# A change to a kernel

A Trainium2 kernel in raw Bass. Each change is traced through the code before it is run; then its result is given, and at the end why.

## The inputs

The reference program's inputs, by name, type and shape:

~~~text
x: float32 [12500, 64]
src: int32 [400000]
dst: int32 [400000]
edge_attr_64: float32 [400000, 64]
edge_type_8: int32 [400000]
node_type_4: int32 [12500]
L0_gnn_W1: float32 [128, 64]
L0_gnn_b1: float32 [64]
L0_gnn_W2: float32 [64, 64]
L0_gnn_b2: float32 [64]
L1_gnn_u: float32 [128, 64]
L1_gnn_W1: float32 [192, 64]
L1_gnn_b1: float32 [64]
L1_gnn_W2: float32 [64, 64]
L1_gnn_b2: float32 [64]
L2_gnn_W_gc: float32 [64, 3]
L2_gnn_b_gc: float32 [1, 3]
L2_gnn_W_lin: float32 [64, 64]
L2_gnn_b_lin: float32 [64]
L3_gnn_Wk: float32 [4, 64, 64]
L3_gnn_Wq: float32 [4, 64, 64]
L3_gnn_Wv: float32 [4, 64, 64]
L3_gnn_Wa: float32 [4, 64, 64]
L3_gnn_rel_att: float32 [4, 8, 16, 16]
L3_gnn_rel_msg: float32 [4, 8, 16, 16]
L3_gnn_rel_pri: float32 [4, 8]
~~~

## The kernel

This version passes the check below. Parts that the changes do not touch are left out, as marked.

~~~python
from contextlib import ExitStack
import concourse.bass as bass
from concourse import mybir
P = 128
SUB = 5
KS = 5
COLS = SUB * KS
F = 64
NB = 7
H, HD, ET, NTY = 4, 16, 8, 4
HR = HD + 1
ROW3 = H * (HR + 1)
AGW = F + 1
KEY = F + 2
# ... lines 15 to 22 left out
I32 = mybir.dt.int32
# ... lines 24 to 31 left out
def rows(table, index):
    return bass.IndirectOffsetOnAxis(ap=index, axis=0)
class Link:
    def __init__(self, eng, sem, base):
        self.eng, self.sem, self.base, self.n = eng, sem, base, 0
    def __call__(self, ins):
        ins.then_inc(self.sem, 1)
        self.n += 1
        self.eng.wait_ge(self.sem, self.base + self.n)
def gnn_program(nc, x, src, dst, attr, etype, ntype, w, out):
    N, E = x.shape[0], src.shape[0]
    J = E // P
    CL = J // SUB
    T = J // COLS
    NG = T * KS
# ... lines 47 to 51 left out
    assert E == P * SUB * CL and T * KS == CL and T % 2 == 1 and NT % NB == 0 and NBAT % 2 == 0 and NBAT >= 4
    NPAIR = T * PER
# ... lines 54 to 57 left out
    perm_d = scratch("perm", (E, KEY))
# ... lines 59 to 70 left out
    with ExitStack() as ctx, ExitStack() as ctx_a, ExitStack() as ctx_e, ExitStack() as ctx_b, ExitStack() as ctx_p, ExitStack() as ctx_0, ExitStack() as ctx_1, ExitStack() as ctx_2:
        def sb(name, shape, dt=F32, stack=ctx):
            return stack.enter_context(nc.sbuf_tensor(name, shape, dt))
        def sem(name):
            return ctx.enter_context(nc.semaphore(name))
# ... lines 76 to 79 left out
        src_i = sb("src_i", [P, SUB, CL + KS], I32)
        t_idx = sb("t_idx", [P, SUB, CL + KS], I32)
        cont = sb("cont", [P, SUB, CL + KS])
        first_i = sb("first_i", [P, SUB], I32)
# ... lines 84 to 88 left out
        iota_i = sb("iota_i", [P, P], I32)
        iota_bf = sb("iota_bf", [P, P], BF16)
        up_bf = sb("up_bf", [P, P], BF16)
        lo_bf = sb("lo_bf", [P, P], BF16)
        marks = sb("marks", [P, 20])
        eps_c = sb("eps_c", [P, 1])
        far_c = sb("far_c", [P, 1])
        deg = sb("deg", [P, NT])
        dmask = sb("dmask", [P, NT])
        rdeg = sb("rdeg", [P, NT])
        start_x = sb("start_x", [P, NT], I32)
        end_x = sb("end_x", [P, NT], I32)
        before_i = sb("before_i", [P, SUB], I32)
        head_x = sb("head_x", [P, SUB], I32)
        joined_x = sb("joined_x", [P, SUB], I32)
        head_n = sb("head_n", [P, SUB])
        apart = sb("apart", [P, SUB])
        dr = sb("dr", [P, NT])
        fj = sb("fj", [P, NC])
        fjp = sb("fjp", [P, NC])
        nt_i = sb("nt_i", [P, NT], I32)
        nmask = sb("nmask", [P, NTY, NT + 1])
        w_ab = sb("w_ab", [F, 2, F])
        b1_0 = sb("b1_0", [P, F])
        b2_0 = sb("b2_0", [P, F])
        w2_0 = sb("w2_0", [P, 2, F])
        w1_1 = sb("w1_1", [P, F])
        w1u_1 = sb("w1u_1", [F, F])
        u_col = sb("u_col", [F, 1])
        b1_1 = sb("b1_1", [F, 1])
        c_1 = sb("c_1", [F, 1])
        w2_1 = sb("w2_1", [F + 1, F])
        w_2 = sb("w_2", [F, F + 3])
        bgc = sb("bgc", [P, 3])
        blin = sb("blin", [P, F])
        w_kvq = sb("w_kvq", [P, NTY // 2, 3 * F])
        w_a3 = sb("w_a3", [F, NTY, F])
        w_rel = sb("w_rel", [P, ET, F])
        pri = sb("pri", [F, H, ET])
        cnt = sb("cnt", [P, NT])
        lo_of = sb("lo_of", [P, NPAIR])
        pair_i = sb("pair_i", [1, 2, NPAIR], I32)
        A = ctx_a
        s_hb = sb("s_hb", [P, SUB, CL + KS], BF16, A)
        d_hi = sb("d_hi", [P, SUB, CL + KS], U8, A)
        d_lo = sb("d_lo", [P, SUB, CL + KS], U8, A)
        zeros = sb("zeros", [P, COLS * F], F32, A)
        at = [sb(f"at{i}", [P, SUB, KS, KEY], F32, A) for i in range(2)]
        st_sh = [sb(f"st_sh{i}", [P, SUB, KS], BF16, A) for i in range(2)]
# ... lines 138 to 143 stand in the diff
        ends = sb("ends", [P, 4, NT], F32, A)
        ends_i = sb("ends_i", [P, NT], I32, A)
        jj = sb("jj", [P, NPAIR], I32, A)
        endT = sb("endT", [NT, 1], F32, A)
        words = side[:].rearrange("p t f -> p (t f)")
        dst_i = words[:, NT * F // 2:NT * F // 2 + SUB * CL].bitcast(I32).rearrange("p (s i) -> p s i", s=SUB)
        same = words[:, NT * F // 4:NT * F // 4 + SUB * CL // 4 + 1].bitcast(U8)[:, 0:SUB * CL].rearrange(
            "p (s i) -> p s i", s=SUB)
        C = ctx_p
        part_i = sb("part_i", [P, SUB, CL], I32, C)
        of_hi = [sb(f"of_hi{i}", [P, CHUNK, HIS], BF16, C) for i in range(2)]
        of_lo = [sb(f"of_lo{i}", [P, CHUNK, LOS], BF16, C) for i in range(2)]
        own_c = sb("own_c", [GRP * HIS, GRP], F32, C)
        own_h = sb("own_h", [GRP * HIS, HIS], F32, C)
        joint = sb("joint", [GRP * HIS, SUB, GRP, LOS], F32, C)
        by_lo = sb("by_lo", [GRP * HIS, SUB, LOS], F32, C)
        by_h = sb("by_h", [GRP * HIS, SUB, HIS * LOS], F32, C)
        C.close()
        joins_i = sb("joins_i", [1, 2, NC], I32, A)
        joins = sb("joins", [1, 2, NC], F32, A)
        rat = sb("rat", [F, ET, F], F32, A)
        xst = sb("xst", [P, NB, F], F32, A)
        bst = [sb(f"bst{i}", [P, NB, F], F32, A) for i in range(2)]
        xTs = [sb(f"xTs{i}", [F, NB, P], F32, A) for i in range(2)]
        oh_s = [sb(f"oh_s{i}", [P, SUB, NT], BF16, A) for i in range(2)]
        oh_lo = [sb(f"oh_lo{i}", [P, SUB, P], BF16, A) for i in range(2)]
        oh_hi = [sb(f"oh_hi{i}", [P, SUB, NT], BF16, A) for i in range(2)]
        prod = [sb(f"prod{i}", [P, SUB, NT], F32, A) for i in range(2)]
        past = sb("past", [NT, NPAIR], F32, A)
        nwork = sb("nwork", [P, 8, NT], F32, A)
        nwork_i = sb("nwork_i", [P, NT], I32, A)
        A.close()
        gi = [sb(f"gi{i}", [P, SUB, KS], I32) for i in range(2)]
        ct = [sb(f"ct{i}", [P, SUB, KS]) for i in range(2)]
        pn = [sb(f"pn{i}", [P, SUB, KS]) for i in range(2)]
        cur = sb("cur", [P, SUB, F])
        zst = sb("zst", [P, SUB, ROW3])
        ar = sb("ar", [P, SUB, H])
        mp = sb("mp", [P, SUB, H])
        dm = [sb(f"dm{i}", [P, 2, SUB, H]) for i in range(2)]
        al = [sb(f"al{i}", [P, SUB, H]) for i in range(2)]
        first_rows = sb("first_rows", [P, SUB, F])
        tails = sb("tails", [P, SUB, 2, H * HR])
        heads = sb("heads", [P, SUB, ROW3])
        hw = sb("hw", [P, 3, SUB, H])
        hc = sb("hc", [P, SUB, H * HR])
        sm = sb("sm", [P, 8, NB])
        s4 = sb("s4", [P, 6, NB, H])
        EDG = ctx_e
        gat = sb("gat", [P, KS, SUB, 2 * F], F32, EDG)
        edge0 = [sb(f"edge0{i}", [P, SUB, KS, F], F32, EDG) for i in range(2)]
        run_sb = [sb(f"run_sb{i}", [P, SUB, KS * ROW3], F32, EDG) for i in range(2)]
        p1 = sb("p1", [P, SUB, F], F32, EDG)
        ub = [sb(f"ub{i}", [P, SUB, F], F32, EDG) for i in range(2)]
        hT = [sb(f"hT{i}", [P, 3, P], F32, EDG) for i in range(2)]
        blk = [sb(f"blk{i}", [P, SUB, KEY], F32, EDG) for i in range(PER)]
        ohb = [sb(f"ohb{i}", [P, SUB, P], F32, ctx_b) for i in range(2)]
        ctx_b.close()
        pr = sb("pr", [P, SUB, F], F32, EDG)
        wm = [sb(f"wm{i}", [P, SUB, H, HR], F32, EDG) for i in range(2)]
        ta = sb("ta", [P, SUB, H, HR], F32, EDG)
        EDG.close()
        r1 = sb("r1", [P, NT, ROW3])
        ya = [sb(f"ya{i}", [P, NB, F]) for i in range(3)]
        yb = [sb(f"yb{i}", [P, NB, F]) for i in range(3)]
        sq = sb("sq", [P, NB, F])
        cT = sb("cT", [P, NB, P])
        N0 = ctx_0
        tailT = sb("tailT", [P, 2, NC], F32, N0)
        fullT = sb("fullT", [P, 2, NC], F32, N0)
        carT = sb("carT", [P, 2, NC + 1], F32, N0)
        N0.close()
        N1 = ctx_1
        comb = [sb(f"comb{i}", [P, NB, 2 * F], F32, N1) for i in range(3)]
        hTn = sb("hTn", [F + 1, NB, P], F32, N1)
        N1.close()
        N2 = ctx_2
        xm = [sb(f"xm{i}", [P, NB, NTY, F], F32, N2) for i in range(2)]
        xmT = [sb(f"xmT{i}", [P, NTY // 2, P], F32, N2) for i in range(2)]
        kvT = [sb(f"kvT{i}", [P, P], F32, N2) for i in range(2)]
        trow = [sb(f"trow{i}", [P, ET, 2 * F], F32, N2) for i in range(2)]
        N2.close()
        sel = sb("sel", [P, NB, NTY, F])
        src_in = sem("sources_in")
        ids_in, w_in, x_in, oob_in = sem("ids_in"), sem("w_in"), sem("x_in"), sem("joins_in")
        pre, prep_m, wprep2, prep_x = sem("pre"), sem("prep_m"), sem("wprep2"), sem("parts_done")
# ... lines 230 to 235 stand in the diff
        a_st, a_col, a_cnt, a_sum, a_base, a_init, a_oh, a_od, a_pos, a_prod, a_adv, a_red, a_idx, a_hist, a_pre, a_done = [
            sem("a_" + n) for n in ("staged", "key_column", "counted", "totals", "base", "start", "onehot", "onehot_dst",
                                    "ranks", "prod", "advance", "hist_step", "index", "hist", "prefix", "indices")]
        a_tab, a_end, a_ctm = sem("a_pair_tables"), sem("a_ends"), sem("a_count_sums")
        a_ld = [sem(f"a_ld{i}") for i in range(2)]
        a_sc = [sem(f"a_scat{i}") for i in range(2)]
        p_ld = [sem(f"p_block{i}") for i in range(PER)]
        p_oh, p_mm, p_ac, p_zero = [sem("p_" + n) for n in ("onehot", "sums", "added", "zeroed")]
        fr, fr_w, scat = sem("first_rows_in"), sem("first_rows_out"), sem("starts_scattered")
        b_p1, b_a, b_s, b_u, b_tr, b_h, b_msg, b_st = [
            sem("b_" + n) for n in ("open", "side", "run", "sum", "tr", "relu", "msg", "staged")]
        c_t1, c_s, c_st = sem("c_keep"), sem("c_run"), sem("c_staged")
        d_q, d_pr, d_ar, d_mp, d_m, d_dm, d_ex, d_wm, d_ta, d_acc, d_st = [
            sem("d_" + n) for n in ("side", "prod", "score", "open", "max", "diff", "exp", "wmsg",
                                    "decay", "acc", "staged")]
        g_in = [sem(f"gat_in{i}") for i in range(KS)]
        e_in = [sem(f"side_in{i}") for i in range(2)]
        r_out = [sem(f"run_out{i}") for i in range(2)]
        k_tl, k_tr, k_ev, k_fu, k_tb, k_row, k_in, k_fix, k_sc = [
            sem("k_" + n) for n in ("tails", "tr", "ev", "full", "trback", "rows", "heads_in", "heads_out", "scan")]
        prv = sem("before_in")
        n_r = [sem(f"n_rows{b}") for b in range(NBAT)]
        n_use, n_v, n_s, n_rt, n_m, n_ev = [{c: sem(f"n{c}_{n}") for c in "123"} for n in
                                            ("used", "dve", "squares", "root", "pe", "act")]
        n_out = {c: sem(f"n{c}_out") for c in "12"}
        tp1, tp2, tp4, tq = sem("t_xT"), sem("t_proj"), sem("t_prod"), sem("t_queries")
        ta1, ta2, ta3, tv = sem("t_xT_sb"), sem("t_kvT_sb"), sem("t_rows"), sem("t_masked")
        t_o = [sem(f"t_out{i}") for i in range(2)]
        ch_pre, ch_k = sem("ch_pre"), sem("ch_k")
        ch_n = {c: sem(f"ch_n{c}") for c in "123"}
        o_out = sem("out_written")
        def run_view(tp, width):
            return run_sb[tp][:, :, 0:KS * width].rearrange("p s (k f) -> p s k f", f=width)
        ZR = 10
        SPREAD = [[0], [1], [2, 3], [4], [5]]
        def tiles_of(tp):
            return (T + 1 - tp) // 2
        def sides(n, t, tp):
            return 16 * n * tiles_of(tp) + t * 8 + (16 if tp == 0 else 8)
        def gathered(eng, n, t, k):
            eng.wait_ge(g_in[k], (n * T + t) * (16 * SUB) + 16 * SUB)
        def scattered(eng, t, tp):
            eng.wait_ge(a_sc[tp], t * (8 * COLS) - (0 if tp == 0 else 8 * COLS))
        def all_scattered(eng):
            for tp in range(2):
                eng.wait_ge(a_sc[tp], 16 * COLS * ((T + 1 - tp) // 2))
# ... lines 282 to 295 left out
        def with_products(eng, body, products):
# ... lines 297 to 299 left out
            for first, last, more in ((2, NBAT - 1, True), (NBAT, T - 2, False)):
# ... lines 301 to 305 left out
            body(T - 1, 0, False)
        def each_iteration(eng, body):
            body(0, 0, True)
            with loop(eng, 1, T - 1, 2) as t:
# ... lines 310 to 337 left out
        def _(sp):
# ... lines 339 to 348 left out
            with nc.allow_non_contiguous_dma("small index rows"):
# ... lines 350 to 354 left out
            def load_attr(t, tp, first):
                if not first:
                    scattered(sp, t, tp)
                for s in range(SUB):
                    sp.dma_start(at[tp][:, s, :, 0:F], chains(attr)[:, s, bass.ds(t * (KS * F), KS * F)].rearrange(
# ... lines 360 to 363 left out
            with nc.allow_non_contiguous_dma("weights and small index rows"):
# ... lines 365 to 377 left out
            with loop(sp, NBAT + 2, T - 1, 2) as t:
                load_attr(t, 0, False)
                load_attr(t + 1, 1, False)
            load_attr(T - 1, 0, False)
            def first_out(n):
                sp.wait_ge(fr, 16 * SUB * (n + 1))
                sp.dma_start(chains(starts_d)[:, :, 0:F], first_rows[:]).then_inc(fr_w, 16)
                sp.wait_ge(fr_w, 16 * (n + 1))
            sp.wait_ge(scat, 16 * NT)
            first_out(0)
            blocks_d = perm_d.rearrange("(b p s) f -> p b s f", p=P, s=SUB)
            def load_block(j, i):
                at_block = sp.value_load(pair_i[0:1, 0, bass.ds(j, 1)], min_val=0, max_val=CL - 1)
                sp.dma_start(blk[i][:].unsqueeze(1), blocks_d[:, bass.ds(at_block, 1)]).then_inc(p_ld[i], 16)
            def edge_io(c, side_done, run_done, run_d, width, with_side):
                def load(t, tp):
                    sp.dma_start(edge0[tp][:].rearrange("p s k f -> p s (k f)"),
                                 chains(starts_d)[:, :, bass.ds(t * (KS * F), KS * F)]).then_inc(e_in[tp], 16)
                def store(t, tp):
                    sp.dma_start(chains(run_d)[:, :, bass.ds(t * (KS * width), KS * width)],
                                 run_view(tp, width).rearrange("p s k f -> p s (k f)")).then_inc(r_out[tp], 16)
                def body(t, tp):
                    if c == "b":
                        for i in range(PER):
                            sp.wait_ge(p_mm, t * PER + (i - PER + 1))
                            load_block(t * PER + i, i)
                    if with_side:
                        sp.wait_ge(side_done, t * KS)
                        load(t + 1, 1 - tp)
                    sp.wait_ge(run_done, t * KS)
                    store(t - 1, 1 - tp)
                if with_side:
                    load(0, 0)
                    load(1, 1)
                if c == "b":
                    for i in range(PER):
                        load_block(i, i)
                with loop(sp, 1, T - 3, 2) as t:
                    body(t, 1)
                    body(t + 1, 0)
                body(T - 2, 1)
                if c == "b":
                    for i in range(PER):
                        sp.wait_ge(p_mm, (T - 1) * PER + (i - PER + 1))
                        load_block((T - 1) * PER + i, i)
                sp.wait_ge(run_done, (T - 1) * KS)
                store(T - 2, 1)
                sp.wait_ge(run_done, T * KS)
                store(T - 1, 0)
# ... lines 427 to 433 stand in the diff
            all_scattered(sp)
            edge_io("b", b_a, b_s, run0, F, True)
            def table_out(c, b, table):
                sp.wait_ge(n_use[c], b + 1)
                sp.dma_start(node_tiles(table)[:, bass.ds(b * NB, NB), :], x_sb[:, bass.ds(b * NB, NB), :]
                             ).then_inc(n_out[c], 16)
            with loop(sp, 0, NBAT) as b:
                table_out("1", b, tab_x2)
            edge_io("c", None, c_s, run2, F, False)
            t_rows = tab_t.rearrange("(t p e) f -> p t (e f)", p=P, e=ET)
            with loop(sp, 0, NBAT - 1, 2) as b0:
                for j in range(2 * NB):
                    n = b0 * NB + j
                    sp.wait_ge(ta3, n * 2 + 4)
                    sp.dma_start(t_rows[:, bass.ds(n, 1), :], trow[j % 2][:].rearrange("p e f -> p (e f)").unsqueeze(1)
                                 ).then_inc(t_o[j % 2], 16)
                    if j % NB == NB - 1:
                        b = b0 + j // NB
                        sp.wait_ge(tq, b + 1)
                        sp.dma_start(node_tiles(tab_q)[:, bass.ds(b * NB, NB), :], side[:, bass.ds(b * NB, NB), :]
                                     ).then_inc(n_out["2"], 16)
            sp.wait_ge(scat, 2 * 16 * NT)
            first_out(1)
            edge_io("d", d_q, d_acc, run3, ROW3, True)
            for b in range(NBAT):
                sp.wait_ge(n_use["3"], b + 1)
                n = NB - (b == NBAT - 1)
                sp.dma_start(node_tiles(out[0:N - LAST, :])[:, b * NB:b * NB + n, :], x_sb[:, b * NB:b * NB + n, :]
                             ).then_inc(o_out, 16)
            sp.dma_start(out[N - LAST:N, :], x_sb[0:LAST, NT - 1, :]).then_inc(o_out, 16)
            sp.wait_ge(o_out, 16 * (NBAT + 1))
        @block.gpsimd
        def _(pool):
            pool.memset(ident[:], 0.0).then_inc(cst_p, 1)
            pool.memset(upper[:], 1.0).then_inc(cst_p, 1)
            pool.iota(head_x[:], [[CL, SUB]], base=-1, channel_multiplier=SUB * CL).then_inc(cst_p, 1)
            pool.iota(iota_i[:], [[1, P]], base=0, channel_multiplier=0).then_inc(cst_p, 1)
            pool.iota(jj[:], [[1, NPAIR]], base=0, channel_multiplier=0).then_inc(cst_p, 1)
            pool.wait_ge(cst_p, 5)
            pool.affine_select(out=ident[:], in_=ident[:], compare_op=ALU.not_equal, fill=1.0, base=0,
                               pattern=[[-1, P]], channel_multiplier=1).then_inc(cst_p, 1)
            pool.affine_select(out=upper[:], in_=upper[:], compare_op=ALU.is_ge, fill=0.0, base=-1,
                               pattern=[[1, P]], channel_multiplier=-1).then_inc(cst_p, 1)
            pool.memset(own_c[:], 1.0).then_inc(cst_c, 1)
            pool.memset(own_h[:], 0.0).then_inc(cst_c, 1)
            pool.wait_ge(cst_c, 2)
            pool.affine_select(out=own_c[:], in_=own_c[:], compare_op=ALU.is_ge, fill=0.0, base=0,
                               pattern=[[-HIS, GRP]], channel_multiplier=1).then_inc(cst_c, 1)
            pool.wait_ge(cst_c, 3)
            pool.affine_select(out=own_c[:], in_=own_c[:], compare_op=ALU.is_ge, fill=0.0, base=HIS - 1,
                               pattern=[[HIS, GRP]], channel_multiplier=-1).then_inc(cst_c, 1)
            for c in range(GRP):
                pool.wait_ge(cst_c, 4 + c)
                pool.affine_select(out=own_h[:], in_=own_h[:], compare_op=ALU.not_equal, fill=1.0, base=-HIS * c,
                                   pattern=[[-1, HIS]], channel_multiplier=1).then_inc(cst_c, 1)
# ... lines 489 to 501 stand in the diff
                pool.wait_ge(table_ready, ready)
                for i in range(SUB):
                    pool.indirect_dma_start(first_rows[:, i, :], None, table, rows(table, first_i[:, i:i + 1])
                                            ).then_inc(fr, 16)
            def to_starts(t):
                pool.indirect_dma_start(starts_d, rows(starts_d, start_x[:, t:t + 1]), side[:, t, :], None,
                                        bounds_check=E - 1, oob_is_err=False).then_inc(scat, 16)
            pool.wait_ge(l_ao, 16)
            pool.wait_ge(a_done, 1)
            pool.wait_ge(e0_z, 16 * T)
            first_of_chains(tab_a, l_ao, 16)
            for t in range(NT):
                to_starts(t)
            for i in range(2):
                pool.wait_ge(l_out[i], 16 + 8 * NBAT)
            def tensor_steps(t, k):
                opened = [i for step in SPREAD[:(k + 2) % KS + 1] for i in step]
                pool.wait_ge(b_msg, t * KS + (k - 3))
                pool.wait_ge(p_mm, t * PER + len(opened) - (PER if k < 3 else 0))
            def gathers(c, table, width, staged, per, used):
                def body(t, tp, first):
                    pool.wait_ge(staged, (t + 1) * per)
                    pool.nop(nofuse=True)
                    for k in range(KS):
                        if c == "b" and not first:
                            tensor_steps(t, k)
                        if c == "d" and not first:
                            pool.wait_ge(d_acc, t * KS + (k - 2))
                        if not first:
                            pool.wait_ge(used, t * KS + (k - 1 if c == "c" else k - KS + 1))
                            pool.nop(nofuse=True)
                        for s in range(SUB):
                            pool.indirect_dma_start(gat[:, k, s, 0:width], None, table,
                                                    rows(table, gi[tp][:, s, k:k + 1])).then_inc(g_in[k], 16)
                each_iteration(pool, body)
            def node_rows(run_d, width, n):
                for tp in range(2):
                    pool.wait_ge(r_out[tp], 16 + 16 * (n + 1) * tiles_of(tp))
                for s in range(SUB):
                    pool.indirect_dma_start(heads[:, s, 0:width], None, run_d, rows(run_d, head_x[:, s:s + 1])
                                            ).then_inc(k_in, 16)
                pool.wait_ge(k_row, n + 1)
                for s in range(SUB):
                    pool.indirect_dma_start(run_d, rows(run_d, joined_x[:, s:s + 1]), heads[:, s, 0:width], None,
                                            bounds_check=E - 1, oob_is_err=False).then_inc(k_fix, 16)
                pool.wait_ge(k_fix, 16 * SUB * (n + 1))
                for t in range(NT):
                    pool.indirect_dma_start(r1[:, t, 0:width], None, run_d, rows(run_d, end_x[:, t:t + 1])
                                            ).then_inc(n_r[t // NB], 16)
            gathers("b", tab_b, F, b_st, 2, b_u)
            node_rows(run0, F, 0)
            pool.wait_ge(n_out["1"], 16 * NBAT)
            gathers("c", tab_x2, F, c_st, 2, c_s)
            node_rows(run2, F, 1)
            pool.wait_ge(fr_w, 16)
            for tp in range(2):
                pool.wait_ge(e_in[tp], 16 * tiles_of(tp))
            for b in range(NBAT):
                pool.wait_ge(tq, b + 1)
                for t in range(b * NB, (b + 1) * NB):
                    to_starts(t)
            first_of_chains(tab_q, n_out["2"], 16 * NBAT)
            for i in range(2):
                pool.wait_ge(t_o[i], 16 + 8 * NT)
            gathers("d", tab_t, 2 * F, d_st, 2, d_wm)
            node_rows(run3, ROW3, 2)
        @block.scalar
        def _(act):
            act.wait_ge(zeroed, ZR)
            def stage_x(b):
                act.activation(xst[:], x_sb[:, bass.ds(b * NB, NB), :], ACT.Copy).then_inc(l_st, 1)
            def products(b, i):
                act.wait_ge(l_tr, b + 1)
                stage_x(b + 1)
                act.activation(xTs[i][:, 0:4, :], pair[0][0:F, 0:512].rearrange("p (c n) -> p c n", c=4),
                               ACT.Copy).then_inc(l_ev, 1)
                act.activation(xTs[i][:, 4:NB, :], pair[0][0:F, 512:512 + (NB - 4) * P]
                               .rearrange("p (c n) -> p c n", n=P), ACT.Copy).then_inc(l_ev, 1)
                act.wait_ge(l_mm, b + 1)
                act.wait_ge(l_out[i], b * 8 + (16 if i == 0 else 8))
                act.activation(bst[i][:], pair[1][:, 0:NB * P].rearrange("p (c n) -> p c n", n=P)[:, :, F:2 * F],
                               ACT.Copy).then_inc(l_b, 1)
            def stage_a(t, tp):
                cs = bass.ds(t * KS, KS)
                act.activation(st_sh[tp][:], s_hb[:, :, cs], ACT.Copy).then_inc(a_st, 1)
                act.activation(st_dh[tp][:], d_hi[:, :, cs], ACT.Copy).then_inc(a_st, 1)
                act.activation(st_dl[tp][:], d_lo[:, :, cs], ACT.Copy).then_inc(a_st, 1)
            def key_column(t, tp):
                act.activation(at[tp][:, :, :, AGW], src_i[:, :, bass.ds(t * KS, KS)], ACT.Copy).then_inc(a_col, 1)
# ... lines 591 to 608 stand in the diff
                act.activation(gi[tp][:], index[:, :, cs], ACT.Copy).then_inc(st, 1)
                if not with_pen:
                    act.activation(ct[tp][:], cont[:, :, cs], ACT.Copy).then_inc(st, 1)
                else:
                    act.activation(pn[tp][:], cont[:, :, cs], ACT.Copy, bias=-FAR, scale=FAR).then_inc(st, 1)
            act.wait_ge(a_done, 1)
            stage("b", b_st, src_i, 0, 0, True)
            def phase_b(t, tp, first):
                for k in range(KS):
                    n = t * KS + k
                    act.wait_ge(b_tr, n + 1)
                    if not (first and k < 2):
                        act.wait_ge(b_msg, n - 1)
                    q = (tp + k) % 2
                    act.activation(hT[q][:, 0:2, :], bank[q][:, 0:256].rearrange("p (c n) -> p c n", c=2),
                                   ACT.Relu).then_inc(b_h, 1)
                    act.activation(hT[q][0:F, 2, :], bank[q][0:F, 256:384], ACT.Relu).then_inc(b_h, 1)
                    if k == 2:
                        if not first:
                            act.wait_ge(b_s, t * KS)
                        stage("b", b_st, src_i, t + 1, 1 - tp, True)
            each_iteration(act, phase_b)
            def root(c, n, lane):
                act.wait_ge(n_s[c], n + 1)
                act.activation(sm[:, lane + 2, :], sm[:, lane + 1, :], ACT.Sqrt, bias=eps_c[:, 0:1], scale=1.0 / F
                               ).then_inc(n_rt[c], 1)
            def node_columns(c, m):
                for i, n, source in ((0, 4, 0), (4, NB - 4, 512)):
                    act.activation(cT[0:m, i:i + n, :], pair[0][0:m, source:source + n * P].rearrange(
                        "p (c n) -> p c n", c=n), ACT.Copy).then_inc(n_ev[c], 1)
            def hidden1(b):
                act.wait_ge(n_m["1"], hidden_made(b))
                for i, n, source in ((0, 4, 0), (4, NB - 4, 512)):
                    act.activation(hTn[0:F, i:i + n, :], pair[1][0:F, source:source + n * P].rearrange(
                        "p (c n) -> p c n", c=n), ACT.Relu, bias=c_1[:, 0:1]).then_inc(n_ev["1"], 1)
            def columns1(b):
                act.wait_ge(n_m["1"], columns_made(b))
                node_columns("1", P)
            def update1(b):
                act.wait_ge(n_m["1"], update_made(b))
                if b >= 3:
                    act.wait_ge(n_use["1"], b - 2)
                act.activation(yb[b % 3][:], bank[0][:, 0:NB * F].rearrange("p (c f) -> p c f", c=NB), ACT.Relu
                               ).then_inc(n_ev["1"], 1)
            root("1", 0, 0)
            columns1(0)
# ... lines 655 to 676 left out
            def evac_xm(n):
                act.wait_ge(tp1, n + 1)
                act.activation(xmT[n % 2][:], bank[0][:, n % 2 * 256:n % 2 * 256 + 256].rearrange("p (a n) -> p a n", a=2),
                               ACT.Copy).then_inc(ta1, 1)
            def evac_kv(n):
                act.wait_ge(tp2, n + 1)
                act.activation(kvT[n % 2][:], bank[1][:, n % 2 * P:n % 2 * P + P], ACT.Copy).then_inc(ta2, 1)
            def evac_rows(n):
                for hb in range(2):
# ... lines 686 to 688 left out
                    act.activation(trow[n % 2][:, :, hb * F:(hb + 1) * F],
                                   pair[1][:, 512 * hb:512 * hb + 512].rearrange("p (e f) -> p e f", e=ET),
                                   ACT.Copy).then_inc(ta3, 1)
# ... lines 692 to 726 left out
            def columns3(b):
                act.wait_ge(n_m["3"], b * 2 + 1)
                for i, n in ((0, 4), (4, NB - 4)):
                    act.activation(cT[0:F, i:i + n, :], bank[i // 4][0:F, 0:n * P].rearrange("p (c n) -> p c n", c=n),
                                   ACT.Copy).then_inc(n_ev["3"], 1)
# ... lines 732 to 737 left out
        def _(pe):
            def transposes(dst_pair, source, m):
                pe.nop(nofuse=True)
# ... lines 741 to 764 left out
            def products(b, i):
                if isinstance(b, int) and b == 0:
# ... lines 767 to 818 left out
            def rows_T(t, tp, k, early):
# ... lines 820 to 824 left out
                pe.nop(nofuse=True)
# ... lines 826 to 859 left out
            messages(T - 1, 0, KS - 1, False)
# ... lines 861 to 904 left out
            def xm_T(n):
# ... lines 906 to 908 left out
                pe.nop(nofuse=True)
# ... lines 910 to 926 left out
            def typed_rows(n):
                pe.wait_ge(ta2, n + 1)
                pe.wait_ge(ta3, n * 2 + 2)
                pe.nop(nofuse=True)
# ... lines 931 to 952 left out
            for b in range(NBAT):
                pe.wait_ge(n_v["3"], b + 1)
                pe.nop(nofuse=True)
# ... lines 956 to 967 left out
        def _(v):
# ... lines 969 to 989 left out
            for i in range(2):
                v.memset(at[i][:, :, :, F:F + 1], 1.0).then_inc(pre, 1)
# ... lines 992 to 1069 left out
                    TS(nmask[:, ty, 0:NT], nt_i[:], float(ty), None, ALU.is_equal).then_inc(wprep2, 1)
                token().then_inc(wprep, 2)
                v.wait_ge(oob_in, 32)
                link(TT(joins[0:1, 0, 1:NC], joins_i[0:1, 0, 1:NC], joins_i[0:1, 1, 0:NC - 1], ALU.is_equal))
                link(TT(joins[0:1, 1, :], joins_i[0:1, 0, :], joins_i[0:1, 1, :], ALU.is_equal))
                link(TT(joins[0:1, 0, :], joins[0:1, 0, :], joins[0:1, 1, :], ALU.mult))
                token().then_inc(wprep, 1)
                v.wait_ge(prep_m, 3)
                TT(w_rel[0:F, :, 0:F].rearrange("p e (h d) -> p e h d", h=H),
                   bank[0][0:F, :].rearrange("p (e h d) -> p e h d", e=ET, h=H),
                   spread(pri[:].rearrange("p h e -> p e h"), HD), ALU.mult).then_inc(wprep, 1)
                TT(c_1[:], bank[1][0:F, 0:1], b1_1[:], ALU.add).then_inc(wprep2, 1)
                link(v.tensor_copy(fj[:], pair[0][:, 0:NC]))
                TS(fjp[:], fj[:], 1.0, FAR, ALU.subtract, ALU.mult).then_inc(wprep, 1)
            def side_rows(b, i):
                if isinstance(b, int):
                    [weights, heads_of_chains][b]()
                v.wait_ge(l_b, b + 1)
                TT(side[:, bass.ds(b * NB, NB), :],
                   pair[1][:, 0:NB * P].rearrange("p (c n) -> p c n", n=P)[:, :, 0:F],
                   spread_mid(b1_0[:], NB), ALU.add).then_inc(l_a, 1)
            v.wait_ge(a_init, 1)
            def compare(t, tp, k, first):
                q = (tp + k) % 2
                n = t * KS + k
                if not (first and k < 2):
                    v.wait_ge(a_adv, n - 1)
                TT(oh_s[q][:], spread_mid(iota_bf[:, 0:NT], SUB), spread(st_sh[tp][:, :, k], NT), ALU.is_equal
                   ).then_inc(a_oh, 1)
                if not (first and k < 2):
                    v.wait_ge(a_red, n - 1)
                TT(oh_lo[q][:], spread_mid(iota_bf[:], SUB), spread(st_dl[tp][:, :, k], P), ALU.is_equal
                   ).then_inc(a_od, 1)
                TT(oh_hi[q][:], spread_mid(iota_bf[:, 0:NT], SUB), spread(st_dh[tp][:, :, k], NT), ALU.is_equal
                   ).then_inc(a_od, 1)
            def positions(t, tp, k, first):
                n = t * KS + k
                q = (tp + k) % 2
                v.wait_ge(a_pos, n + 1)
                if not (first and k < 2):
                    v.wait_ge(a_idx, n - 1)
                TT(prod[q][:], bank[3][:, 0:SUB * NT].rearrange("p (s h) -> p s h", s=SUB), oh_s[q][:], ALU.mult
                   ).then_inc(a_prod, 1)
                v.wait_ge(a_prod, n + 1)
                with nc.allow_low_precision(reason="one whole number of each row is not zero"):
                    v.tensor_reduce(ag_idx[tp][:, k, :], prod[q][:], AX, ALU.add).then_inc(a_idx, 1)
# ... lines 1116 to 1122 stand in the diff
                        positions(t, tp, k - 1, first)
                positions(t, tp, KS - 1, first)
            with_products(v, phase_a, side_rows)
            v.wait_ge(a_hist, 1)
            v.tensor_copy(deg[:], bank[2][:, 0:NT]).then_inc(a_pre, 1)
            v.wait_ge(a_hist, 2)
            W = lambda i: nwork[:, i, :]
            link(v.tensor_copy(W(0), bank[1][:, 0:NT]))
            v.tensor_tensor_scan(W(1), ones[:, 0:NT], W(0), 0.0, ALU.mult, ALU.add).then_inc(ch_pre, 1)
            link.n += 1
            v.wait_ge(ch_pre, link.n)
            link(TT(W(1), W(1), W(0), ALU.subtract))
            link(TT(W(1), W(1), bank[0][:, 0:NT], ALU.add))
            link(TT(W(2), W(1), deg[:], ALU.add))
            link(TS(W(2), W(2), -1.0, 0.0, ALU.add, ALU.max))
            link(v.tensor_copy(end_x[:, 0:NT], W(2)))
            link(TS(W(3), deg[:], 0.0, SKIP, ALU.is_equal, ALU.mult))
            link(TT(start_x[:], W(1), W(3), ALU.add))
            link(TS(dmask[:], deg[:], 1.0, None, ALU.min))
            link(TS(W(4), deg[:], 1.0, None, ALU.max))
            link(v.reciprocal(rdeg[:], W(4)))
            link(TT(dr[:], rdeg[:], dmask[:], ALU.mult))
            U = lambda i: ends[:, i, :]
            link(TS(U(2), U(1), -(NC - 1) / 2.0, 1.0 / NC, ALU.add, ALU.mult))
            link(v.tensor_copy(ends_i[:], U(2)))
            link(v.tensor_copy(U(2), ends_i[:]))
            link(TS(U(2), U(2), float(CL - 1), None, ALU.min))
            TT(U(3), U(2), hcol[:, 0:NT], ALU.add).then_inc(a_end, 1)
            v.wait_ge(a_hist, 3)
            link(v.tensor_copy(endT[:], bank[2][0:NT, 0:1]))
            TS(past[:], jj[0:NT, :], endT[:, 0:1], None, ALU.is_gt).then_inc(a_end, 1)
            v.wait_ge(a_hist, 4)
            link(TS(lo_of[:], pair[0][:, 0:NPAIR], float(P), None, ALU.mult))
            link(TT(past[0:1, :], jj[0:1, :], pair[0][0:1, 0:NPAIR], ALU.subtract))
            link(TS(pair_i[0:1, 0, :], past[0:1, :], float(CL - 1), None, ALU.min))
            TS(pair_i[0:1, 1, :], pair[0][0:1, 0:NPAIR], float(NT - 1), None, ALU.min).then_inc(a_tab, 1)
# ... lines 1159 to 1165 stand in the diff
            link(v.memset(zst[:], 0.0))
            link(v.memset(cur[:], 0.0))
            v.wait_ge(wprep2, NTY + 1)
            token().then_inc(a_done, 1)
            def cols(a, b):
                return a[:, b * NB:(b + 1) * NB]
            def x_rows(b):
                return x_sb[:, b * NB:(b + 1) * NB, :]
            spare = tails[:].rearrange("p s a f -> p (s a f)")[:, 0:NB * F].rearrange("p (c f) -> p c f", c=NB)
            for b in range(NBAT):
                link(TT(spare, spread_mid(b2_0[:], NB), spread(cols(dmask, b), F), ALU.mult))
                link(TT(x_rows(b), x_rows(b), spare, ALU.add))
            def previous(tp, k, width, first):
                if k:
                    return run_view(tp, width)[:, :, k - 1, :]
                return zst[:, :, 0:width] if first else run_view(1 - tp, width)[:, :, KS - 1, :]
            def begin(tp, k):
                return v.copy_predicated(cur[:], spread(pn[tp][:, :, k].bitcast(I32), F), edge0[tp][:, :, k, :])
            def open_max(t, tp, k, first):
                TT(p1[:], previous(tp, k, F, first), spread(pn[tp][:, :, k], F), ALU.add).then_inc(b_p1, 1)
            def run_max(t, tp, k):
                n = t * KS + k
                if k == 0:
                    v.wait_ge(r_out[tp], sides(0, t, tp))
                v.wait_ge(b_msg, n + 1)
                v.wait_ge(b_p1, n + 1)
                TT(run_view(tp, F)[:, :, k, :], p1[:],
                   bank[2 + (tp + k) % 2][:, 0:SUB * F].rearrange("p (s f) -> p s f", s=SUB), ALU.max
                   ).then_inc(b_s, 1)
            v.wait_ge(scat, 16 * NT)
            v.memset(side[:], 0.0).then_inc(p_zero, 1)
            v.wait_ge(p_zero, 1)
            def open_bucket(t, i, first):
                j = t * PER + i
                v.wait_ge(p_ld[i], t * 16 + 16)
                if not (first and i < 2):
                    v.wait_ge(p_mm, j - 1)
                v.scalar_tensor_tensor(ohb[i % 2][:], spread_mid(iota_bf[:], SUB), lo_of[:, bass.ds(j, 1)],
                                       spread(blk[i][:, :, AGW], P), ALU.add, ALU.is_equal).then_inc(p_oh, 1)
            def add_bucket(j, i, first):
                tile = v.value_load(pair_i[0:1, 1, bass.ds(j, 1)], min_val=0, max_val=NT - 1)
                v.wait_ge(p_mm, j + 1)
                if not first:
                    v.wait_ge(p_ac, j)
                TT(side[:, bass.ds(tile, 1), :], side[:, bass.ds(tile, 1), :], pair[i % 2][:, 0:F].unsqueeze(1), ALU.add)
                TT(cnt[:, bass.ds(tile, 1)], cnt[:, bass.ds(tile, 1)], pair[i % 2][:, F:AGW], ALU.add).then_inc(p_ac, 1)
            def phase_b(t, tp, first):
                v.wait_ge(b_st, t * 2 + 2)
                v.wait_ge(e_in[tp], sides(0, t, tp))
                for k in range(KS):
# ... lines 1216 to 1224 left out
                    v.nop(nofuse=True)
# ... lines 1226 to 1240 left out
            add_bucket(T * PER - 1, PER - 1, False)
            v.wait_ge(p_ac, T * PER)
            for k in (KS - 2, KS - 1):
                v.wait_ge(b_s, (T - 1) * KS + k)
                open_max(T - 1, 0, k, False)
                run_max(T - 1, 0, k)
# ... lines 1247 to 1418 left out
            def phase_d(t, tp, first):
# ... lines 1420 to 1422 left out
                for k in range(KS):
# ... lines 1424 to 1428 left out
                    v.nop(nofuse=True)
# ... lines 1430 to 1455 left out
            weigh(T - 1, 0, KS - 1)
            decay(T - 1, 0, KS - 1, False)
            accumulate(T - 1, 0, KS - 1)
# ... lines 1459 to 1491 left out
def kernel(**inputs):
# ... lines 1493 to 1498 left out
    laid["L2_W_lin_T"] = _np.ascontiguousarray(_np.asarray(inputs["L2_gnn_W_lin"]).T)
# ... lines 1500 to 1509 left out
~~~

## The check

Each version is built for the chip and then run in the instruction-level simulator with its race detector on. The run must end, and the outputs must be finite and agree with the reference within bounds. A version can fail by a data race, a semaphore race, a deadlock, NaN or inf, wrong values, a read of memory that it has not written, or a refusal by the build. The simulator fills memory that was never written with NaN and refuses most reads of bytes that still belong to an earlier tile.

## Change 1, to the kernel above

~~~diff
--- before.py
+++ after.py
@@ -138,6 +138,7 @@
         st_dh = [sb(f"st_dh{i}", [P, SUB, KS], BF16, A) for i in range(2)]
         st_dl = [sb(f"st_dl{i}", [P, SUB, KS], BF16, A) for i in range(2)]
         ag_idx = [sb(f"ag_idx{i}", [P, KS, SUB], I32, A) for i in range(2)]
+        sc_idx = [sb(f"sc_idx{i}", [P, KS, SUB], I32, A) for i in range(2)]
         hcol = sb("hcol", [P, P], F32, A)
         cntp = sb("cntp", [P, SUB, NT], F32, A)
         base = sb("base", [P, SUB, NT], F32, A)
@@ -230,6 +231,7 @@
         cst_c = sem("cst_c")
         cst_p, cst_v, zeroed, prep, wprep = sem("cst_p"), sem("cst_v"), sem("zeroed"), sem("prep"), sem("wprep")
         e0_z = sem("starts_zeroed")
+        a_cp = sem("ranks_copied")
         l_st, l_tr, l_ev, l_mm, l_a, l_b, l_ao = [sem("l_" + n) for n in
                                                  ("staged", "tr", "ev", "mm", "a", "b", "a_out")]
         l_out = [sem(f"l_b_out{i}") for i in range(2)]
@@ -427,7 +429,7 @@
                 for tp in range(2):
                     sp.wait_ge(r_out[tp], 16 + 16 * ("bcd".index(c) + 1) * tiles_of(tp))
             sp.wait_ge(a_st, 3 * (T + 1))
-            sp.wait_ge(a_col, T + 1)
+            sp.wait_ge(a_col, T)
             sp.wait_ge(a_tab, 1)
             for i in range(2):
                 sp.wait_ge(l_out[i], 16 + 8 * NBAT)
@@ -489,13 +491,16 @@
             def scatter(t, tp, first):
                 pool.wait_ge(a_ld[tp], t * (8 * SUB) + (16 * SUB if tp == 0 else 8 * SUB))
                 pool.wait_ge(a_col, t + 1)
+                if not first:
+                    pool.wait_ge(a_cp, t + KS)
                 pool.nop(nofuse=True)
                 for k in range(KS):
-                    pool.wait_ge(a_idx, t * KS + (k + 1))
-                    pool.nop(nofuse=True)
+                    if first:
+                        pool.wait_ge(a_cp, k + 1)
+                        pool.nop(nofuse=True)
                     for s in range(SUB):
                         pool.indirect_dma_start(
-                            perm_d, rows(perm_d, ag_idx[tp][:, k, s:s + 1]), at[tp][:, s, k, :], None
+                            perm_d, rows(perm_d, sc_idx[tp][:, k, s:s + 1]), at[tp][:, s, k, :], None
                             ).then_inc(a_sc[tp], 16)
             each_iteration(pool, scatter)
             def first_of_chains(table, table_ready, ready):
@@ -591,18 +596,26 @@
             act.wait_ge(prep, 1)
             stage_a(0, 0)
             key_column(0, 0)
+            stage_a(1, 1)
             act.wait_ge(x_in, 64)
             act.wait_ge(prep_x, 2)
             stage_x(0)
             def phase_a(t, tp, first):
                 act.dma_start(starts_d.rearrange("(p j) f -> p (j f)", p=P)[:, bass.ds(t * (COLS * F), COLS * F)],
                               zeros[:]).then_inc(e0_z, 16)
-                if not first:
-                    act.wait_ge(a_idx, t * KS)
-                stage_a(t + 1, 1 - tp)
-                if not first:
-                    scattered(act, t + 1, 1 - tp)
-                key_column(t + 1, 1 - tp)
+                if first:
+                    for k in range(KS):
+                        act.wait_ge(a_idx, k + 1)
+                        act.activation(sc_idx[tp][:, k, :], ag_idx[tp][:, k, :], ACT.Copy).then_inc(a_cp, 1)
+                    stage_a(t + 2, tp)
+                    return
+                act.wait_ge(a_idx, t * KS + KS)
+                if not isinstance(t, int) or t < T - 1:
+                    stage_a(t + 2, tp)
+                if not isinstance(t, int) or t >= 2:
+                    scattered(act, t, tp)
+                key_column(t, tp)
+                act.activation(sc_idx[tp][:], ag_idx[tp][:], ACT.Copy).then_inc(a_cp, 1)
             with_products(act, phase_a, products)
             def stage(c, st, index, t, tp, with_pen):
                 cs = bass.ds(t * KS, KS)
@@ -1116,7 +1129,7 @@
             def phase_a(t, tp, first):
                 v.wait_ge(a_st, t * 3 + 3)
                 if not isinstance(t, int) or t >= 2:
-                    scattered(v, t, tp)
+                    v.wait_ge(a_cp, t + (KS - 2))
                 for k in range(KS):
                     compare(t, tp, k, first)
                     if k:
@@ -1159,7 +1172,7 @@
             v.wait_ge(a_tab, 1)
             all_scattered(v)
             v.wait_ge(a_st, 3 * (T + 1))
-            v.wait_ge(a_col, T + 1)
+            v.wait_ge(a_col, T)
             for i in range(2):
                 v.wait_ge(l_out[i], 16 + 8 * NBAT)
             link(v.memset(cnt[:], 0.0))
~~~

### Trace

1. The diff by hunk.
- SBUF: `sc_idx[0..1]`, [128, 5, 5] I32, is added in stack A behind `ag_idx`.
- Semaphore `a_cp` is added.
- sp: the wait on `a_col` before phase b drops from T+1 to T.
- pool: `scatter` waits `a_cp` instead of `a_idx` and takes its offsets from `sc_idx[tp]`.
- act: `stage_a(1, 1)` moves to the prologue. `phase_a` now waits for iteration t itself, stages t+2, writes key column t and copies `ag_idx` to `sc_idx`.
- vector: `phase_a` waits `a_cp >= t + (KS - 2)` instead of `scattered(v, t, tp)`.
- vector: the final `a_col` wait drops to T.

2. Build questions. `sc_idx` costs 2*25*4 = 200 bytes per partition, and the total cannot be formed from the printed lines. Growth is small. The new operation is an ACT Copy, SBUF to SBUF, I32 to I32. The Trainium skill's ScalarE page gives fp32 internal compute, so integers below 2^24 survive. `ag_idx` holds row numbers below E, one nonzero whole number per reduction from fp32 values, so the copy is exact at ordinary E. One more semaphore is added.

3. Counts of `a_cp`. At t=0, act issues five copies with `a_cp` 1..5, each after `act.wait_ge(a_idx, k + 1)`. From t=1 there is one increment per iteration, so after iteration t the value is t+5. Pool at t=0 waits k+1, reading `sc_idx[0][:, k, :]`, which is exactly what copy k wrote. At t=1 it waits 6, at t=2 it waits 7, and at T-1 it waits T+4, the final value. Only act increments, in program order, and nothing clears the semaphore.

4. Can DVE overwrite `ag_idx[tp]` before act has read it? Writer t must follow copy t-2. At t=2 the wait is 2+3 = 5, all five copies of iteration 0. At t=3 it is 6, the copy of iteration 1. At T-1 it is T+2, the copy of T-3. At t=1 the buffer `ag_idx[1]` has no earlier reader. The reader of `ag_idx` is now act only, so dropping the scatter wait loses nothing for this buffer. DVE writes `at` only in the early memset, so that removal frees nothing else.

5. Can act overwrite `sc_idx[tp]` or the key column while a scatter reads them? For t>=2, `scattered(act, t, tp)` precedes both. At t=2 the threshold on `a_sc[0]` is 16*25 = 400, all 25 DMAs of iteration 0. At t=3, `a_sc[1]` needs 24*25-8*25 = 400, all of iteration 1. At t=4 it is 800. The skipped wait at t=1 concerns `at[1]` and `sc_idx[1]`, neither of which has been scattered yet. The full semaphore value means the data landed, so the sources were read.

6. Key columns. The prologue writes column 0. Iteration 0 returns before `key_column`, and iterations 1..T-1 write their own. Pool's `pool.wait_ge(a_col, t + 1)` gets 1 at t=0, 2 at t=1 and T at T-1. The total is T, which agrees with both changed waits. The old extra padded column T no longer exists and no printed line reads it. The other columns of `at[1]`, from `load_attr` and the ones memset, are different bytes.

7. Staging. The prologue stages 0 and 1, giving `a_st` = 6. Iteration 0 stages 2, iteration 1 stages 3, and iteration T-2 stages T. T-1 stages nothing through `t < T - 1`. There are T+1 stagings, so the waits for 3*(T+1) are met. DVE at t waits 3t+3: stages 0..t. Stage T reads columns CL..CL+KS-1, inside the CL+KS allocation, as the former stage T did.

8. Does `stage_a(t + 2, tp)` overwrite `st_sh[tp]` while DVE compares t? Act first has `a_idx >= t*KS + KS`. The last `positions(t, tp, KS-1)` is issued after all compares of t and waits `a_pos`, which PE raises from the one-hots of that step. The PE lines are left out, but the old wait before restaging had the same strength: all indices of the parity being overwritten. At t=0 the loop reaches `a_idx` 5 before stage 2.

9. The moved `stage_a(1, 1)` now reads `s_hb`, `d_hi` and `d_lo` columns 5..9 before `x_in` and `prep_x`. It follows `act.wait_ge(prep, 1)`, the same wait that admits columns 0..4. The producers are left out, so whether one increment covers whole tensors cannot be read directly. The printed lines show no split by columns.

10. Deadlock: act now waits for all of iteration t before `products(t)`. DVE's `phase_a(t)` finishes every `positions` call before `side_rows`, so it does not need `l_b` of t. It needs `a_st` of stage t, issued in act's iteration t-2, and `a_cp` of t-2, also earlier. PE's interleaving and lines of `with_products` are left out; the shared body/products form suggests ranks of t precede products t. Pool's scatter t needs the copy of t, issued before `products(t)`. Act's scatter wait at t concerns t-2. `load_attr(t)` on sp concerns scatter t-2 too. Every edge points backwards.

11. `first` flags. `each_iteration` gives True only at t=0. For `with_products` the prefix is left out. The old act code needed `scattered(act, 2, 0)` at t=1 under `not first`, which implies False there. In the dynamic loops t is at least 2 and at most T-2, so the non-int branches (always stage, always wait for scatters) are correct. The peel T-1 is an int.

12. Reuse after stack A closes. `all_scattered` on sp and DVE covers the last `sc_idx` reads. The last copy read `ag_idx` before the last scatter, so it is covered as well. `a_st` covers act's stagings, and act's `gi` writes follow `a_done`. The shift changes which later buffers overlay which, but those waits go by finished work, not by where a buffer lies.

13. Weighing. The riskiest new access is the ACT write of `sc_idx[tp]` under the DMAs of t-2. It is closed by `scattered(act, t, tp)`, and its partner, DVE's rewrite of `ag_idx`, is closed by `v.wait_ge(a_cp, t + (KS - 2))`. Residual doubt lies in the unseen PE order and in what `prep` covers. The forecast is that the version passes.

Verdict before the run: it passes the check (chance of passing: 87 in 100).

### Result

The version passed the check. It also gave the right result on a Trainium2 chip.

## Why change 1 passed

A near version deadlocked:

~~~text
DeadlockException: Deadlock detected!
simulate(): machine quiescent with 11 timeline(s) still parked — deadlock:
  The program has branches, so an instruction said to be still to come may never run.
  Core 0: DVE is stuck at I-10748 (EventSemaphore, just before kernel.py:1178): a_key_column (Sem127) is 125 and must be >= 126. Everything found on this core that adds to it has run; ACT I-4344 (Activation, kernel.py:595) is the last in program order.
  Core 0: PE is stuck at I-7137 (EventSemaphore, just before kernel.py:840): a_indices (Sem141) is 0 and must be >= 1. DVE I-10756 (Memset, kernel.py:987) would add 1, but comes 5 instructions after I-10748, where DVE is stuck.
[cut]
~~~

From that version to this one:

~~~diff
--- before.py
+++ after.py
@@ -1173,5 +1173,5 @@
             all_scattered(v)
             v.wait_ge(a_st, 3 * (T + 1))
-            v.wait_ge(a_col, T + 1)
+            v.wait_ge(a_col, T)
             for i in range(2):
                 v.wait_ge(l_out[i], 16 + 8 * NBAT)
~~~

The change removes the last key-column write. Before it, the prologue wrote column 0 and iteration t wrote t+1, so `a_col` ended at T+1. Now the prologue writes column 0, iteration 0 returns early, and iterations 1 to T-1 call `key_column(t, tp)`, so `a_col` ends at T. A wait left at T+1 can never pass. This rule comes from the code and the message.

The near version kept `v.wait_ge(a_col, T + 1)`. Its message reports `a_key_column` at 125 with 126 required and every found contributor already run, so T is 125. PE waits for `a_indices`, which DVE raises only after that wait. The passing version's `v.wait_ge(a_col, T)` is met exactly.

Early buffer reuse was the other risk. At t=2, `scattered(act, t, tp)` demands 400 on `a_sc[0]`, all 25 scatters of iteration 0, before act rewrites `sc_idx[0]` or the key column. The DMA page says that a full increment means the data has landed. `v.wait_ge(a_cp, t + (KS - 2))` demands 5 at t=2, so all five copies have read `ag_idx[0]` before DVE writes it again. Neither of these two waits was removed in a run shown (not run).

The trace in hindsight. The forecast was right. Step 6 decided it: it counted T key columns and matched both changed waits, and the near version's 125 confirms that total. Steps 4 and 5 closed the buffer reuse with correct thresholds. Steps 8, 9, 10 and 11 rested partly on left-out lines: the PE order, what `prep` covers, and the loop prefix of `with_products`. The pass shows that these held in the simulator and that the chip run came out right, without displaying the lines.

To carry over. When a change moves a producer from writing t+1 to writing t, recount its semaphore's final total and compare it with every later wait on every engine that names it.
